# A change to a kernel

A Trainium2 kernel in raw Bass. Each change is traced through the code before it is run; then its result is given, and at the end why.

## The inputs

From the reference program:

~~~python
kernel_name = 'mk_adaln_d1_jaxref_r4_91c680'
~~~

The reference program's inputs, by name, type and shape:

~~~text
L0_attn_x: float32 [16, 512, 256]
L0_attn_Wq: float32 [512, 256]
L0_attn_Wkv_down: float32 [64, 256]
L0_attn_Wk_up: float32 [512, 64]
L0_attn_Wv_up: float32 [512, 64]
L0_attn_Wo: float32 [256, 512]
L0_ffn_Wr: float32 [256, 8]
L0_ffn_br: float32 [8]
L0_ffn_W1: float32 [8, 256, 1024]
L0_ffn_b1: float32 [8, 1024]
L0_ffn_W2: float32 [8, 1024, 256]
L0_ffn_b2: float32 [8, 256]
L0_ffn_gamma: float32 [256]
L0_ffn_beta: float32 [256]
L0_ffn_token_mask: int32 [4, 512]
L0_c: float32 [16, 256]
L0_wmod: float32 [256, 1536]
~~~

## The kernel

This version passes the check below. Parts that the changes do not touch are left out, as marked.

~~~python
# ... lines 1 to 7 stand in the diff
NB, T, D = 16, 512, 256
H, R = 8, 64
KC = D // P
TC = T // P
NT = NB * T
NCH = NT // P
E, F = 8, 1024
CAP = -(-NT * 5 // (E * 4))
BLK = 256
# ... lines 17 to 22 stand in the diff
    def done(self, ins):
        ins.then_inc(self.sem, self.step)
    def wait(self, eng, b, k):
        value = b * (self.per * self.step) + (k + 1) * self.step + self.base
        if not isinstance(value, int) or value > self.base:
            eng.wait_ge(self.sem, value)
# ... lines 29 to 37 left out
    def done(self, ins):
        ins.then_inc(self.sem, 16)
    def wait(self, eng, b):
        eng.wait_ge(self.sem, b * 8 + (16 - 8 * self.parity))
# ... lines 42 to 52 left out
def rsqrt_and_shift(dve, mv, v, y, t, nmr):
    newton = [
        lambda: dve.tensor_tensor(t, y, y, ALU.mult),
        lambda: dve.scalar_tensor_tensor(out=t, in0=t, scalar=-0.5, in1=v, op0=ALU.mult, op1=ALU.mult),
        lambda: dve.scalar_tensor_tensor(out=y, in0=t, scalar=1.5, in1=y, op0=ALU.add, op1=ALU.mult)]
    return [
        lambda: dve.tensor_scalar(v, mv[:, :, 1], EPS, None, ALU.add),
        lambda: dve.tensor_scalar(t.bitcast(U32), v.bitcast(U32), 1, None, ALU.logical_shift_right),
        lambda: dve.tensor_scalar(y.bitcast(U32), t.bitcast(U32), -1.0, float(RSQRT_SEED), ALU.mult, ALU.add),
        *newton, *newton, *newton,
        lambda: dve.scalar_tensor_tensor(out=nmr, in0=mv[:, :, 0], scalar=-1.0, in1=y, op0=ALU.mult, op1=ALU.mult)]
def build_program(nc, ap, out):
    top = ExitStack()
    with top:
        def sb(name, shape, dt=F32, ctx=top):
            return ctx.enter_context(nc.sbuf_tensor(name, shape, dt))
        def sem(name, ctx=top):
            return ctx.enter_context(nc.semaphore(name))
        PS = top.enter_context(nc.psum_tensor("PS", [P, 8, 512], F32))
# ... lines 72 to 75 left out
        m = dict(ktab_dram=ktab_dram, PS=PS, h2_dram=h2_dram, acc_dram=acc_dram, mod_dram=mod_dram)
        m["X1"] = sb("X1", [P, NCH, D])
        m["IDENT"] = sb("IDENT", [P, P])
        m["LOGITS"] = sb("LOGITS", [P, NCH, E])
        with ExitStack() as attn:
            def sba(name, shape, dt=F32):
                return sb(name, shape, dt, attn)
            for k, shape, dt in (
                    ("AH", [P, KC, H * R], F32R), ("AL", [P, KC, H * R], F32R),
                    ("DH", [P, KC, 2 * R], F32R), ("DL", [P, KC, 2 * R], F32R),
                    ("GH", [P, H // 2, D], F32R), ("GL", [P, H // 2, D], F32R),
# ... lines 87 to 93 stand in the diff
            attention(nc, ap, m, sem, sba)
        m["IDX"] = sb("IDX", [P, E * CAP // P], U32)
        m["INFO"] = sb("INFO", [1, 4 * E], I32)
        for phase in (route, experts):
# ... lines 98 to 101 left out
def setup(nc, ap, m, sem):
    PS, IDENT = m["PS"], m["IDENT"]
    with ExitStack() as ctx:
        def sb(name, shape, dt=F32):
            return ctx.enter_context(nc.sbuf_tensor(name, shape, dt))
        C = sb("C", [NB, D]); SG = sb("SG", [NB, D]); ST = sb("STc", [P, KC, NB])
        WM = sb("WM", [P, KC, 6 * D])
        WQ = sb("WQ", [R, H, D]); WK = sb("WK", [R, H, R]); WV = sb("WV", [R, H, R])
        WO = sb("WO", [P, KC, H * R]); WOT = sb("WOT", [R, H, D]); WD = sb("WD", [R, D])
# ... lines 111 to 117 left out
        silu_ps = PS[:, 0, 0:KC * NB].rearrange("p (k b) -> p k b", k=KC)
        modt_ps = PS[:, 1, 0:4 * NB].rearrange("p (j b) -> p j b", j=4)
        wdt_ps = PS[:, 2, 0:KC * R].rearrange("p (k r) -> p k r", k=KC)
        with nc.Block() as block:
            @block.sync
            def _(sp):
                sp.dma_start(C[:, :], ap["L0_c"]).then_inc(s_in, 16)
                sp.dma_start(WM[:, :, :], ap["L0_wmod"].rearrange("(k p) n -> p k n", p=P)).then_inc(s_in, 16)
                for j, name in enumerate(("L0_ffn_gamma", "L0_ffn_beta")):
                    sp.dma_start(GB[:, j, :], ap[name].partition_broadcast(NB)).then_inc(s_in, 16)
                sp.dma_start(WD[:, :], ap["L0_attn_Wkv_down"]).then_inc(s_w, 16)
                sp.dma_start(WQ[:, :, :], ap["L0_attn_Wq"].rearrange("(h d) n -> d h n", h=H)).then_inc(s_w, 16)
                sp.dma_start(WK[:, :, :], ap["L0_attn_Wk_up"].rearrange("(h d) n -> d h n", h=H)).then_inc(s_w, 16)
                sp.dma_start(WV[:, :, :], ap["L0_attn_Wv_up"].rearrange("(h d) n -> d h n", h=H)).then_inc(s_w, 16)
# ... lines 132 to 145 left out
            def _(pool):
                pool.memset(IDENT[:, :], 0.0).then_inc(s_id, 1)
                pool.wait_ge(s_id, 1)
                pool.affine_select(out=IDENT[:, :], in_=IDENT[:, :], compare_op=ALU.not_equal, fill=1.0, base=0,
                                   pattern=[[-1, P]], channel_multiplier=1).then_inc(s_id, 1)
# ... lines 151 to 158 stand in the diff
            def _(act):
                act.wait_ge(s_in, 64)
                act.activation(SG[:, :], C[:, :], ACT.Silu).then_inc(s_act, 1)
                act.wait_ge(s_pe, PE_WDT)
                for j in range(2):
                    act.activation(m["DH"][:, :, j * R:(j + 1) * R], wdt_ps, ACT.Copy).then_inc(s_act, 1)
                act.wait_ge(s_pe, PE_A)
                for k in range(KC):
                    act.activation(m["AH"][:, k, :], PS[:, 3 + k, :], ACT.Copy, scale=float(R) ** -0.5).then_inc(s_act, 1)
                act.wait_ge(s_pe, PE_WOT)
                for j in range(4):
                    act.activation(WOT[:, 2 * j:2 * j + 2, :], PS[0:R, 4 + j, :].rearrange("p (h n) -> p h n", h=2),
                                   ACT.Copy).then_inc(s_act, 1)
                for j in range(4):
                    act.wait_ge(s_pe, PE_G + j)
                    for odd in range(2):
                        act.activation(m["GH"][odd * R:(odd + 1) * R, j, :], PS[0:R, j, odd * D:(odd + 1) * D],
                                       ACT.Copy).then_inc(s_act, 1)
            SILU, DH_DONE, AH_DONE, WOT_DONE = 1, 3, 5, 9
            @block.tensor
            def _(pe):
                pe.wait_ge(s_id, 2)
                pe.wait_ge(s_act, SILU)
                for k in range(KC):
                    last = pe.transpose(silu_ps[:, k, :], SG[:, k * P:(k + 1) * P], IDENT[0:NB, 0:NB])
                last.then_inc(s_pe, 1)
                pe.wait_ge(s_dve, 1)
                for j in range(3):
                    for k in range(KC):
                        last = pe.matmul(PS[0:NB, 5 + j, :], ST[:, k, :], WM[:, k, j * 512:(j + 1) * 512],
# ... lines 189 to 196 left out
                for k in range(KC):
                    last = pe.transpose(wdt_ps[:, k, :], WD[:, k * P:(k + 1) * P], IDENT[0:R, 0:R])
                last.then_inc(s_pe, 1)
                for k in range(KC):
                    for h in range(H):
                        last = pe.matmul(PS[:, 3 + k, h * R:(h + 1) * R], WQ[:, h, k * P:(k + 1) * P], WK[:, h, :],
# ... lines 203 to 207 left out
                for h in range(H):
                    for k in range(KC):
                        last = pe.transpose(PS[0:R, 4 + h // 2, (h % 2) * D + k * P:(h % 2) * D + (k + 1) * P],
                                            WO[:, k, h * R:(h + 1) * R], IDENT[:, :])
                last.then_inc(s_pe, 1)
                pe.wait_ge(s_act, WOT_DONE)
                for h in range(H):
                    last = pe.matmul(PS[0:R, h // 2, (h % 2) * D:(h % 2 + 1) * D], WV[:, h, :], WOT[:, h, :],
# ... lines 216 to 219 left out
            def _(dve):
# ... lines 221 to 225 left out
                chain(dve.tensor_scalar(m["CA1"][:, :, :], modt_ps[:, 2:4, :], 1.0, None, ALU.add))
                for j, src in enumerate((PS[0:NB, 6, 0:D], PS[0:NB, 7, D:2 * D])):
                    sign, g = MA[:, j, :], MR[:, 4 * j, :]
                    chain(dve.tensor_scalar(sign, src, 0.0, 2.0, ALU.is_ge, ALU.mult))
                    chain(dve.tensor_scalar(sign, sign, -1.0, None, ALU.add))
                    chain(dve.tensor_tensor(g, src, sign, ALU.mult))
                    chain(dve.scalar_tensor_tensor(out=g, in0=g, scalar=0.25, in1=sign, op0=ALU.max, op1=ALU.mult))
                chain(dve.tensor_scalar(MR[:, 1, :], PS[0:NB, 7, 0:D], 1.0, None, ALU.add))
                chain(dve.tensor_copy(MR[:, 2, :], PS[0:NB, 6, D:2 * D]))
                dve.wait_ge(s_act, DH_DONE)
                for j in range(2):
                    chain(dve.tensor_tensor(m["DL"][:, :, j * R:(j + 1) * R], wdt_ps,
                                            m["DH"][:, :, j * R:(j + 1) * R].bitcast(F32), ALU.subtract))
                dve.wait_ge(s_act, AH_DONE)
                for k in range(KC):
                    chain(dve.scalar_tensor_tensor(out=m["AL"][:, k, :], in0=PS[:, 3 + k, :], scalar=float(R) ** -0.5,
                                                   in1=m["AH"][:, k, :].bitcast(F32), op0=ALU.mult,
                                                   op1=ALU.subtract))
                chain(dve.tensor_tensor(MR[:, 3, :], MR[:, 4, :], GB[:, 1, :], ALU.mult))
                dve.tensor_tensor(MR[:, 4, :], MR[:, 4, :], GB[:, 0, :], ALU.mult).then_inc(s_mr, 1)
                for j in range(4):
                    dve.wait_ge(s_act, WOT_DONE + 2 * j + 2)
                    for odd in range(2):
                        chain(dve.tensor_tensor(m["GL"][odd * R:(odd + 1) * R, j, :], PS[0:R, j, odd * D:(odd + 1) * D],
                                                m["GH"][odd * R:(odd + 1) * R, j, :].bitcast(F32), ALU.subtract))
def attention(nc, ap, m, sem, sb):
    PS, IDENT, X1, LOGITS = m["PS"], m["IDENT"], m["X1"], m["LOGITS"]
    AH, AL, DH, DL, GH, GL, WR, BR = (m[k] for k in ("AH", "AL", "DH", "DL", "GH", "GL", "WR", "BR"))
    x_rows = ap["L0_attn_x"].rearrange("b (c p) n -> p (b c) n", p=P)
    NHI, NLO = sb("NHI", [P, KC, T], F32R), sb("NLO", [P, KC, T], F32R)
    MODB = sb("MODB", [P, 4, D])
    K1, K2 = sb("K1", [P, 2, T], F32R), m["K2"]
# ... lines 258 to 266 stand in the diff
    NF = TR[:, :].rearrange("p (k n) -> p k n", k=KC)
    H2T = TR[:, :].rearrange("p (c k n) -> p c k n", c=TC, k=KC)
    YT, GATE = sb("YT", [P, 2, D]), sb("GATE", [P, 16])
# ... lines 270 to 272 left out
    def S(name, per, step=1, base=1):
        streams.append(Stream(sem(name), per, step, base))
        return streams[-1]
# ... lines 276 to 284 stand in the diff
    s_norm = [S("norm1", NORM_OPS), S("norm2", NORM_OPS)]
    s_hmul, s_hadd, s_gbb, s_nlo = S("hmul", TC), S("hadd", TC), S("gbb", TC), S("nlo", KC)
    s_xin = m["s_xin"]
    s_modin = [PairStream(sem(f"modin{j}"), j) for j in range(2)]
    s_mdma, s_h2out = S("mdma", H, 16), S("h2out", 2, 16)
    def st_bank(n):
# ... lines 291 to 314 stand in the diff
        return not isinstance(b, int) or 0 <= b < NB
    def job_bank(job):
        return PS[:, 6 + banks[job], :]
    def wait_job_bank(eng, b, job):
        at = ORDER.index(job) - 1
        while True:
            kind, idx, off = ORDER[at % len(ORDER)]
# ... lines 322 to 324 left out
            if banks[kind, idx, off] == banks[job] and exists(bb):
                stream, each = FREED[kind]
# ... lines 327 to 329 left out
    def unit(b, n):
        return b + n // UNITS, n % UNITS
# ... lines 332 to 339 left out
    with nc.Block() as block:
        @block.sync
        def _(sp):
# ... lines 343 to 345 left out
            def body(b, par):
                if not (isinstance(b, int) and b == -2) and exists(b + 3):
# ... lines 348 to 350 left out
                for n in range(UNITS):
                    if n % 4 == 3:
                        tb, h = unit(b, n + 5)
                        h = h // TC
# ... lines 355 to 360 stand in the diff
                        sp.dma_start(MODB[:, :, :], m["mod_dram"][bass.ds(row, 1), 0:4, :].rearrange("a j n -> (a j) n").partition_broadcast(P)
                                     ).then_inc(s_modin[par].sem, 16)
            batches(sp, body)
        @block.gpsimd
        def _(pool):
# ... lines 366 to 371 stand in the diff
                            s_nhi.wait(pool, jb, idx)
# ... lines 373 to 384 stand in the diff
                            c = (n - 18) // 2
                            if n % 2 == 0:
                                s_xn2.wait(pool, pb, c)
                                s_hmul.done(pool.tensor_tensor(H2[:, c, :], H2[:, c, :], MODB[:, 1, :], ALU.mult))
                            else:
                                s_hmul.wait(pool, pb, c)
                                s_hadd.done(pool.tensor_tensor(H2[:, c, :], H2[:, c, :], MODB[:, 2, :], ALU.add))
                        if 26 <= n < 30:
                            c = n - 26
                            x = X1[:, bass.ds(pb * TC + c, 1), :].rearrange("p c n -> p (c n)")
                            s_gbb.done(pool.tensor_tensor(x, x, MODB[:, 3, :], ALU.add))
            batches(pool, body)
        @block.scalar
        def _(act):
            def body(b, par):
                for n in range(UNITS):
                    tb, u = unit(b, n + 1)
# ... lines 402 to 408 stand in the diff
                        if not exists(jb):
                            continue
                        bank = job_bank(job)
                        jp = (par + off) % 2
                        if kind == "mrow":
                            s_mt.wait(act, jb, idx)
                            s_mdma.wait(act, jb, idx - 2)
                            s_mrow.done(act.activation(MROW[:, idx % 2, :], bank[0:TC, 0:P], ACT.Copy))
                        elif kind == "q":
# ... lines 418 to 426 stand in the diff
                            s_latc.done(act.activation(K1[0:R, jp, :], bank[0:R, :], ACT.Copy))
                            s_vt.wait(act, jb - 1, 0)
                            s_latc.done(act.activation(LTF[:, :], bank, ACT.Copy))
                            s_latc.wait(act, jb, 0)
                            s_latc.done(act.activation(K2[0:R, jp, :], K1[0:R, jp, :].bitcast(F32), ACT.Copy))
# ... lines 432 to 439 stand in the diff
                            s_lg.wait(act, jb - 3, 0)
                            s_nf.done(act.activation(NF[:, idx, :], bank, ACT.Identity,
                                                     bias=m["SA"][:, idx, bass.ds(jb, 1)], scale=m["CA1"][:, idx, bass.ds(jb, 1)]))
                        elif kind == "h2t":
                            s_h2t.wait(act, jb, idx)
                            s_lg.wait(act, jb - 1, 0)
                            if exists(jb + 2):
                                s_nlo.wait(act, jb + 2, KC - 1)
                            s_h2c.done(act.activation(H2T[:, idx, :, :], bank[:, 0:D].rearrange("p (k n) -> p k n", k=KC),
                                                      ACT.Copy))
                    if n == 30 and exists(b - 1):
                        row = snap(act, (b - 1) * T)
                        s_hadd.wait(act, b - 1, TC - 1)
                        for dram in (m["h2_dram"], m["acc_dram"]):
                            rows = dram[bass.ds(row, T), :].rearrange("(c p) n -> p c n", p=P)
                            s_h2out.done(act.dma_start(rows, H2[:, :, :]))
                    if n < 4 and exists(b + 1):
# ... lines 457 to 459 left out
                        s_xn1.done(act.activation(XN1[:, c, :], X1[:, bass.ds((b + 1) * TC + c, 1), :].rearrange("p c n -> p (c n)"),
                                                  ACT.Identity, scale=norm[0]["y"][:, c:c + 1], bias=norm[0]["nmr"][:, c:c + 1]))
                    if n in (17, 18) and exists(b - 1):
                        for c in (2 * n - 34, 2 * n - 33):
                            s_norm[1].wait(act, b - 1, NORM_OPS - 1)
                            s_h2out.wait(act, b - 2, 1)
# ... lines 466 to 477 stand in the diff
        def _(dve):
            def gate(which, c):
                dve.memset(GATE[:, which * 8 + c:which * 8 + c + 1], 0.0)
# ... lines 481 to 495 left out
            def norm_scale(which, nb):
# ... lines 497 to 503 left out
                    pending.append(go)
                for k, issue in enumerate(rsqrt_and_shift(dve, w["mv"][:, :, :], *(w[x][:, :] for x in ("v", "y", "t", "nmr")))):
                    queue(2 * TC + k, issue)
# ... lines 507 to 531 stand in the diff
                    normalise(b, n, 0)
                    step()
                    for job in [x for x in ORDER if (at_slot(x) + LAG[x[0]]) % UNITS == n]:
                        kind, idx, off = job
                        jb = b + off - (at_slot(job) + LAG[kind]) // UNITS
                        if not exists(jb):
                            continue
                        bank = job_bank(job)
# ... lines 540 to 547 stand in the diff
                            s_modin[pp].wait(dve, jb)
                            s_proj.wait(dve, jb, idx)
                            s_x1.wait(dve, jb, idx - 1)
                            s_y.done(dve.tensor_tensor(YT[:, idx % 2, :], bank[:, 0:D], MODB[:, 0, :], ALU.mult))
                            s_y.wait(dve, jb, idx)
                            x = X1[:, bass.ds(jb * TC + idx, 1), :].rearrange("p c n -> p (c n)")
                            s_x1.done(dve.tensor_tensor(x, YT[:, idx % 2, :], x, ALU.add))
                            s_x1.wait(dve, jb, idx)
                            norm_stats(1, jb, idx)
                        elif kind == "n1t":
                            s_nf.wait(dve, jb, idx)
                            s_q.wait(dve, jb - 1, 3)
                            s_nhi.done(dve.tensor_copy(NHI[:, idx, :], NF[:, idx, :]))
# ... lines 561 to 566 stand in the diff
                                LOGITS[:, bass.ds(jb * TC, TC), :], bank[:, 0:TC * E].rearrange("p (c e) -> p c e", c=TC),
                                BR[:, :].unsqueeze(1).broadcast_to([P, TC, E]), ALU.add))
                    step()
                    tb, u = unit(b, n + AHEAD)
                    if exists(tb):
                        h, c = u // TC, u % TC
                        s_mx.wait(dve, tb, u)
                        if c == 0:
                            s_mt.wait(dve, tb, h - 2)
                        s_mred.done(dve.tensor_reduce(NMAX[:, h % 2, c:c + 1], mx_bank(u), AX.X, ALU.max, negate=True))
                    normalise(b, n, 1)
                    step()
                    if n in (18, 20, 22, 24) and exists(nb):
# ... lines 580 to 582 left out
                    if n == 26 and exists(nb):
                        norm_scale(0, nb)
                    if n == 13 and exists(pb):
# ... lines 586 to 588 left out
        @block.tensor
        def _(pe):
            def body(b, par):
                for n in range(UNITS):
# ... lines 593 to 601 stand in the diff
                        s_st.done(pe.matmul(st_bank(u), K2[:, kp, keys], Q2[:, h, :], start=False, stop=True))
                    tb, u = unit(b, n + AHEAD)
                    if exists(tb):
# ... lines 605 to 611 stand in the diff
                        kind, idx, off = job
                        jb = b + off
                        if not exists(jb):
                            continue
                        wait_job_bank(pe, b, job)
                        bank = job_bank(job)
                        jp = (par + off) % 2
                        if kind == "mrow":
                            s_mred.wait(pe, jb, TC * idx + TC - 1)
                            s_mt.done(pe.transpose(bank[0:TC, 0:P], NMAX[:, idx % 2, :], IDENT[:, :]))
                        elif kind == "q":
                            s_nhi.wait(pe, jb, KC - 1)
                            s_nlo.wait(pe, jb, KC - 1)
                            cols = slice(2 * idx * R, 2 * (idx + 1) * R)
                            for k in range(KC):
                                last = hi_lo_matmul(pe, bank, (AH[:, k, cols], AL[:, k, cols]),
                                                    (NHI[:, k, :], NLO[:, k, :]), k == 0, k == KC - 1)
                            s_q.done(last)
                        elif kind == "lat":
                            s_nhi.wait(pe, jb, KC - 1)
                            s_nlo.wait(pe, jb, KC - 1)
                            for k in range(KC):
                                last = hi_lo_matmul(pe, bank, (DH[:, k, :], DL[:, k, :]),
# ... lines 635 to 641 stand in the diff
                        elif kind == "n1t":
                            s_xn1.wait(pe, jb, TC - 1)
# ... lines 644 to 649 stand in the diff
                            rows = slice(idx * P, (idx + 1) * P)
                            for p in range(H // 2):
                                last = hi_lo_matmul(pe, bank[:, 0:D], (XH[:, p, rows], XL[:, p, rows]),
                                                    (GH[:, p, :], GL[:, p, :]), p == 0, p == H // 2 - 1)
                            s_proj.done(last)
                        elif kind == "h2t":
                            s_hadd.wait(pe, jb, idx)
                            for k in range(KC):
                                last = pe.transpose(bank[:, k * P:(k + 1) * P], H2[:, idx, k * P:(k + 1) * P], IDENT[:, :])
                            s_h2t.done(last)
                        elif kind == "lg":
                            s_h2c.wait(pe, jb, TC - 1)
                            for c in range(TC):
                                for k in range(KC):
# ... lines 664 to 677 stand in the diff
    NS = NCH // TC
    BIG = 127 * P
    SLOTC = E * CAP // P
    NDIG = 15
# ... lines 682 to 687 left out
    KT, JUNK, GT, EQT, SEL, SCAN, DST, ZT = (sb(x, [P, T]) for x in ("KT", "JUNK", "GT", "EQT", "SEL", "SCAN", "DST", "ZT"))
    DIFF, DIFM = sb("DIFF", [P, P], I32), sb("DIFM", [P, P], I32)
    SAME, LOWER, ONES = sb("SAME", [P, P]), sb("LOWER", [P, P]), sb("ONES", [P, P])
    DIGU, DIGF = sb("DIGU", [P, NDIG + 1, 4], U32), sb("DIGF", [P, NDIG])
    CAND, CNTS = sb("CAND", [P, 2, 4], U32), sb("CNTS", [P, 4])
    PASS, DIG = sb("PASS", [P, 3]), sb("DIG", [P, 1], U32)
# ... lines 694 to 696 left out
    DI, AI, BI = (sb(x, [P, 2 * NCH], U32) for x in ("DI", "AI", "BI"))
# ... lines 698 to 704 left out
    s_pool, s_dve, s_exp, s_key, s_tab = (sem(x) for x in ("s_rpool", "s_rdve", "s_rexp", "s_rkey", "s_rtab"))
# ... lines 706 to 709 left out
    kt_ps = PS[:, 0, :]
    cnt_ps, off_ps, tot_ps = PS[:, 1, 0:3], PS[:, 2, 0:1], PS[:, 3, 0:1]
    dt_ps = PS[:, 4, :]
    list_ps, nb_ps = PS[:, 5, 0:SLOTC], PS[:, 6, 0:E]
    def by_expert(x):
        return x.unsqueeze(2).broadcast_to([P, NCH, E])
    with nc.Block() as block:
        @block.gpsimd
        def _(pool):
# ... lines 719 to 731 left out
            for d in range(NDIG):
                for v in range(1, 4):
                    pool.memset(DIGU[:, d, v:v + 1], v << (2 * (NDIG - 1 - d))).then_inc(s_pool, 1)
                pool.memset(DIGF[:, d:d + 1], float(1 << (2 * (NDIG - 1 - d)))).then_inc(s_pool, 1)
# ... lines 736 to 741 left out
            with pool.Fori(0, STEPS // 2) as i:
                for par in range(2):
                    j = i * 2 + par
                    pool.wait_ge(s_oe, j + 1)
                    pool.tensor_tensor(OA[:, par, :, :], OE[:, par, :, :],
                                       tok[:, bass.ds(j * RING, RING)].unsqueeze(2).broadcast_to([P, RING, SLOTC]),
                                       ALU.mult).then_inc(s_oa, 1)
        @block.scalar
        def _(act):
            act.wait_ge(s_dd, 1)
            act.activation(EX[:, :], DEN[:, :], ACT.Exp).then_inc(s_exp, 1)
            act.wait_ge(s_kt, 1)
            act.activation(KT[:, :], kt_ps, ACT.Copy).then_inc(s_exp, 1)
# ... lines 755 to 764 left out
        def _(pe):
            pe.wait_ge(s_key, TC)
            for q in range(TC):
                last = pe.transpose(kt_ps[:, q * P:(q + 1) * P], KEY[:, q, :, :].rearrange("p c e -> p (c e)"), IDENT[:, :])
# ... lines 769 to 780 left out
            for q in range(TC):
                last = pe.transpose(dt_ps[:, q * P:(q + 1) * P], DST[:, q * P:(q + 1) * P], IDENT[:, :])
# ... lines 783 to 796 left out
        def _(dve):
# ... lines 798 to 803 left out
            link(dve.tensor_scalar(DIFM[:, :], DIFF[:, :], E - 1, None, ALU.bitwise_and))
            link(dve.tensor_scalar(SAME[:, :], DIFM[:, :], 0.0, None, ALU.is_equal))
            link(dve.scalar_tensor_tensor(out=LOWER[:, :], in0=DIFF[:, :], scalar=float(P), in1=SAME[:, :],
                                          op0=ALU.is_gt, op1=ALU.mult))
            rank8 = RANK8[:, :].unsqueeze(1).broadcast_to([P, NCH, E])
            link(dve.tensor_reduce(M1[:, :], LOGITS[:, :, :], AX.X, ALU.max))
            link(dve.tensor_tensor(EQ[:, :, :], LOGITS[:, :, :], by_expert(M1[:, :]), ALU.is_equal))
            link(dve.tensor_tensor(EQ[:, :, :], EQ[:, :, :], rank8, ALU.mult))
            link(dve.tensor_reduce(I1[:, :], EQ[:, :, :], AX.X, ALU.max))
            link(dve.tensor_tensor(OH1[:, :, :], rank8, by_expert(I1[:, :]), ALU.is_equal))
            link(dve.scalar_tensor_tensor(out=L2[:, :, :], in0=OH1[:, :, :], scalar=-3.0e38, in1=LOGITS[:, :, :],
                                          op0=ALU.mult, op1=ALU.add))
            link(dve.tensor_reduce(M2[:, :], L2[:, :, :], AX.X, ALU.max))
            link(dve.tensor_tensor(DEN[:, :], M2[:, :], M1[:, :], ALU.subtract))
            dve.sem_inc(s_dd, 1)
            link(dve.tensor_tensor(EQ[:, :, :], L2[:, :, :], by_expert(M2[:, :]), ALU.is_equal))
            link(dve.tensor_tensor(EQ[:, :, :], EQ[:, :, :], rank8, ALU.mult))
            link(dve.tensor_reduce(I2[:, :], EQ[:, :, :], AX.X, ALU.max))
            link(dve.tensor_tensor(OH2[:, :, :], rank8, by_expert(I2[:, :]), ALU.is_equal))
            dve.wait_ge(s_exp, 1)
            link(dve.tensor_scalar(DEN[:, :], EX[:, :], 1.0, None, ALU.add))
# ... lines 825 to 830 left out
            for q in range(TC):
                dve.scalar_tensor_tensor(out=KEY[:, q, :, :], in0=EQ[:, q::TC, :], scalar=-1.0, in1=OH1[:, q::TC, :],
                                         op0=ALU.add, op1=ALU.add).then_inc(s_key, 1)
            dve.wait_ge(s_pool, POOL_CONSTS)
            dve.tensor_copy(CAND[:, 0, :].bitcast(F32), DIGU[:, 0, :].bitcast(F32)).then_inc(s_db, 1)
            dve.wait_ge(s_exp, 2)
            def digit(d, par):
# ... lines 838 to 842 left out
                dve.tensor_scalar(PASS[:, :], cnt_ps, float(CAP), DIGF[:, bass.ds(d, 1)], ALU.is_ge, ALU.mult).then_inc(s_ab, 1)
                dve.wait_ge(s_ab, d * 2 + 1)
                dve.scalar_tensor_tensor(out=DIG[:, :], in0=PASS[:, 0:1], scalar=PASS[:, 1:2], in1=PASS[:, 2:3],
                                         op0=ALU.add, op1=ALU.add).then_inc(s_ab, 1)
# ... lines 847 to 918 left out
def experts(nc, ap, m, sem, sb):
    PS, IDENT, IDX, INFO = m["PS"], m["IDENT"], m["IDX"], m["INFO"]
    FC, BT = F // P, BLK // P
# ... lines 922 to 933 left out
    def S(name, per, step=1, base=1):
        streams.append(Stream(sem(name), per, step, base))
        return streams[-1]
# ... lines 937 to 941 left out
    s_xh, s_xl, s_gelu, s_hh, s_hl, s_y = S("fxh", KC), S("fxl", KC), S("fgelu", FC), S("fhh", FC), S("fhl", FC), S("fy", BT)
    s_init, s_b, s_b1t, s_b1 = sem("finit"), sem("fb"), sem("fb1t"), sem("fb1")
    xt_bank = PS[:, 0, :]
    xt = xt_bank.rearrange("p (k n) -> p k n", k=KC)
# ... lines 946 to 960 left out
    with nc.Block() as blk:
# ... lines 962 to 975 left out
        def _(pool):
# ... lines 977 to 983 left out
            def scatter(g):
                s_y.wait(pool, g, -1)
# ... lines 986 to 1019 left out
        def _(act):
# ... lines 1021 to 1032 left out
            act.activation(B1[:, :], xt_bank[:, 0:E * FC], ACT.Copy).then_inc(s_b1, 1)
# ... lines 1034 to 1036 left out
        def _(dve):
# ... lines 1038 to 1042 left out
            def block(e, a, g, k):
# ... lines 1044 to 1051 left out
                s_y.wait(dve, g, -1)
# ... lines 1053 to 1073 left out
        def _(pe):
            def block(e, a, g, k):
# ... lines 1076 to 1091 left out
                def mm2(f):
                    if f == 0:
                        s_w2l.wait(pe, a, 0)
                        s_y.wait(pe, g, -1)
# ... lines 1096 to 1107 left out
            pe.transpose(xt_bank[:, 0:E * FC], B1R[:, :], IDENT[0:E * FC, 0:E * FC]).then_inc(s_b1t, 1)
            pe.wait_ge(s_b1, 1)
            each(pe, None, block)
def last_norm(nc, out, m, sem, sb):
# ... lines 1112 to 1119 left out
    def S(name, per, step=1, base=1):
        return Stream(sem(name), per, step, base)
# ... lines 1122 to 1129 left out
    with nc.Block() as block:
# ... lines 1131 to 1147 left out
        def _(dve):
# ... lines 1149 to 1167 left out
            def scale(i, par):
# ... lines 1169 to 1205 left out
def kernel(**inputs):
# ... lines 1207 to 1211 left out
    for name, value in inputs.items():
        arrays[f"in_{name}"] = np.ascontiguousarray(value)
        aps[name] = nc.dram_tensor(f"in_{name}", arrays[f"in_{name}"].shape, mybir.dt.from_np(arrays[f"in_{name}"].dtype),
                                   kind="ExternalInput").ap()
# ... lines 1216 to 1218 left out
~~~

## The check

Each version is built for the chip and then run in the instruction-level simulator with its race detector on. The run must end, and the outputs must be finite and agree with the reference within bounds. A version can fail by a data race, a semaphore race, a deadlock, NaN or inf, wrong values, a read of memory that it has not written, or a refusal by the build. The simulator fills memory that was never written with NaN and refuses most reads of bytes that still belong to an earlier tile.

## Change 1, to the kernel above

~~~diff
--- before.py
+++ after.py
@@ -1,7 +1,7 @@
 from contextlib import ExitStack
 import concourse.bass as bass
 from concourse import mybir
-F32, F32R = mybir.dt.float32, mybir.dt.float32r
+F32, F32R, F16 = mybir.dt.float32, mybir.dt.float32r, mybir.dt.float16
 U32, I32 = mybir.dt.uint32, mybir.dt.int32
 ALU, ACT, AX = mybir.AluOpType, mybir.ActivationFunctionType, mybir.AxisListType
 P = 128
@@ -17,6 +17,10 @@
 EPS = 1e-5
 UNITS = H * TC
 RSQRT_SEED, RSQRT_OPS = 0x5F3759DF, 13
+EXP_BITS, ONE_BIT = 0x7F800000, 1 << 23
+P_SHIFT = 6.9375
+TOP = 12
+VW = 2 * R + 2
 class Stream:
     def __init__(self, sem, per, step, base):
         self.sem, self.per, self.step, self.base = sem, per, step, base
@@ -87,7 +91,7 @@
                     ("WR", [P, KC, E], F32), ("BR", [P, E], F32),
                     ("SA", [P, KC, NB], F32), ("CA1", [P, KC, NB], F32),
                     ("K2", [P, 2, T], F32R), ("Q2", [P, H, T], F32R),
-                    ("V1", [P, 2, TC, 2 * R], F32)):
+                    ("V1", [P, 2, TC, VW], F16)):
                 m[k] = sba(k, shape, dt)
             m["s_xin"] = [PairStream(sem(f"xin{j}"), j) for j in range(2)]
             setup(nc, ap, m, sem)
@@ -151,8 +155,9 @@
                 pool.memset(ZERO[:, :], 0.0).then_inc(s_id, 1)
                 pool.wait_ge(s_id, 3)
                 K2, Q2, V1 = (m[x] for x in ("K2", "Q2", "V1"))
-                for i, (part, value) in enumerate(((K2[R:P, :, :].bitcast(F32), 0.0), (K2[R:R + 1, :, :].bitcast(F32), 1.0),
-                                                   (Q2[R:P, :, :].bitcast(F32), 0.0), (V1[:, :, :, R:2 * R], 1.0))):
+                for i, (part, value) in enumerate(((K2[R:P, :, :].bitcast(F32), 0.0), (K2[R:R + 2, :, :].bitcast(F32), P_SHIFT),
+                                                   (K2[R:R + 1, :, :].bitcast(F32), 1.0), (Q2[R:P, :, :].bitcast(F32), 0.0),
+                                                   (Q2[R:R + 2, :, :].bitcast(F32), 1.0), (V1[:, :, :, :], 1.0))):
                     pool.memset(part, value).then_inc(s_const, 1)
                     pool.wait_ge(s_const, i + 1)
             @block.scalar
@@ -258,9 +263,9 @@
     V1 = m["V1"]
     Q1, Q2 = sb("Q1", [P, H, T], F32R), m["Q2"]
     NMAX, MROW = sb("NMAX", [P, 2, TC]), sb("MROW", [TC, 2, P], F32R)
-    PF = sb("PF", [P, 4, T])
-    RECT, RDEN = sb("RECT", [R, T]), sb("RDEN", [R, T // 32])
-    XF = sb("XF", [P, 2, T])
+    PF, PH, PL = sb("PF", [P, 4, T]), sb("PH", [P, 4, T], F16), sb("PL", [P, 4, T], F16)
+    XS, RDEN, XQ = sb("XS", [P, TC, R]), sb("RDEN", [P, TC]), sb("XQ", [P, 2, TC, 2 * R])
+    VMX, VEX, VSC, VINV = sb("VMX", [P, 1]), sb("VEX", [P, 1]), sb("VSC", [P, 1]), sb("VINV", [P, 2])
     XH, XL = sb("XH", [P, H // 2, T], F32R), sb("XL", [P, H // 2, T], F32R)
     XN1, LTF, H2 = sb("XN1", [P, TC, D]), sb("LTF", [P, T]), sb("H2", [P, TC, D])
     TR = sb("TR", [P, KC * T])
@@ -276,9 +281,12 @@
     s_st, s_mx, s_pv = S("st", UNITS), S("mx", UNITS), S("pv", UNITS)
     s_mt, s_q, s_proj, s_n1t, s_lat, s_vt, s_h2t, s_lg = (
         S("mt", H), S("q", 4), S("proj", TC), S("n1t", KC), S("lat", 1), S("vt", 1), S("h2t", TC), S("lg", 1))
-    s_exp, s_qhi, s_latc, s_v, s_nf = S("exp", UNITS), S("qhi", 16), S("latc", 3), S("vv", 1), S("nf", KC)
+    s_xt = S("xt", H // 2)
+    s_ph, s_pf, s_pl, s_qhi = S("ph", UNITS), S("pf", UNITS), S("pl", UNITS), S("qhi", H)
+    s_qdup = [S(f"qdup{j}", H // 2, 16) for j in range(2)]
+    s_latc, s_vhi, s_vlo, s_lsc, s_nf = S("latc", 3), S("vhi", 1), S("vlo", 1), S("lsc", 6), S("nf", KC)
     s_xn1, s_xn2, s_h2c, s_xhi, s_mrow = S("xn1", TC), S("xn2", TC), S("h2c", TC), S("xhi", H // 2), S("mrow", H)
-    s_mred, s_x, s_qlo, s_nhi, s_klo = S("mred", UNITS), S("x", 4 * H), S("qlo", 8), S("nhi", KC), S("klo", 1)
+    s_mred, s_x, s_qlo, s_nhi, s_klo = S("mred", UNITS), S("x", 3 * H), S("qlo", 8), S("nhi", KC), S("klo", 1)
     s_y, s_x1, s_lgc = S("y", TC), S("x1", TC), S("lgc", 1)
     s_xlo = S("xlo", H // 2)
     NORM_OPS = 2 * TC + RSQRT_OPS
@@ -291,24 +299,24 @@
         return PS[:, n % 2, :]
     def mx_bank(n):
         return PS[:, 2 + n % 2, :]
-    def pv_bank(h):
-        return PS[:, 4 + h % 2, :]
+    pv_blocks = PS[:, 4:6, :].rearrange("p b (k n) -> p (b k) n", k=2)
     AHEAD = 10
-    JOBS = {3: [("mrow", 2, 0)], 5: [("n1t", 0, 1)], 6: [("proj", 0, -1)], 7: [("mrow", 3, 0)], 8: [("proj", 1, -1)],
+    JOBS = {3: [("mrow", 2, 0), ("xt", 3, -1)], 5: [("n1t", 0, 1)], 6: [("proj", 0, -1)], 7: [("mrow", 3, 0)], 8: [("proj", 1, -1)],
             9: [("n1t", 1, 1)], 10: [("proj", 2, -1)], 11: [("mrow", 4, 0)], 12: [("proj", 3, -1)],
-            13: [("lat", 0, 1)], 15: [("mrow", 5, 0)], 16: [("q", 0, 1)], 19: [("mrow", 6, 0), ("q", 1, 1)],
+            13: [("lat", 0, 1)], 14: [("xt", 0, 0)], 15: [("mrow", 5, 0)], 16: [("q", 0, 1)], 18: [("q", 1, 1)],
+            19: [("mrow", 6, 0)], 20: [("xt", 1, 0)],
             22: [("h2t", 0, -1)], 23: [("mrow", 7, 0), ("h2t", 1, -1)], 24: [("q", 2, 1)], 26: [("h2t", 2, -1)],
-            27: [("mrow", 0, 1)], 28: [("h2t", 3, -1)], 29: [("vt", 0, 1), ("lg", 0, -1)],
+            27: [("mrow", 0, 1), ("xt", 2, 0)], 28: [("h2t", 3, -1)], 29: [("vt", 0, 1), ("lg", 0, -1)],
             31: [("mrow", 1, 1), ("q", 3, 1)]}
     ORDER = [j for n in range(UNITS) for j in JOBS.get(n, [])]
-    LAG = {"mrow": 1, "proj": 1, "q": 2, "n1t": 1, "lat": 2, "vt": 1, "lg": 1, "h2t": 0}
+    LAG = {"mrow": 0, "xt": 1, "proj": 1, "q": 1, "n1t": 1, "lat": 1, "vt": 1, "lg": 1, "h2t": 0}
     banks, free = {}, [-1, -1]
     for n, jobs in sorted(JOBS.items()):
         for job in jobs:
             banks[job] = min(x for x in (0, 1) if free[x] <= n)
             free[banks[job]] = n + LAG[job[0]] + 1
-    FREED = {"mrow": (s_mrow, 1), "proj": (s_y, 1), "q": (s_qlo, 2), "n1t": (s_nf, 1), "lat": (s_klo, 1),
-             "vt": (s_v, 1), "h2t": (s_h2c, 1), "lg": (s_lgc, 1)}
+    FREED = {"mrow": (s_mrow, 1), "proj": (s_y, 1), "xt": (s_xlo, 1), "q": (s_qlo, 2), "n1t": (s_nf, 1), "lat": (s_klo, 1),
+             "vt": (s_vlo, 1), "h2t": (s_h2c, 1), "lg": (s_lgc, 1)}
     def at_slot(job):
         return next(n for n, jobs in JOBS.items() if job in jobs)
     def exists(b):
@@ -355,6 +363,13 @@
                         if exists(tb):
                             s_mrow.wait(sp, tb, h)
                             s_mdma.done(sp.dma_start(Q2[R:R + 1, h, :].bitcast(F32), MROW[:, h % 2, :].bitcast(F32)))
+                    for job in JOBS.get(n, []):
+                        if job[0] == "q" and exists(b + job[2]):
+                            for odd in range(2):
+                                h = 2 * job[1] + odd
+                                s_qhi.wait(sp, b + job[2], h)
+                                s_qdup[odd].done(sp.dma_start(Q1[(1 - odd) * R:(2 - odd) * R, h, :].bitcast(F32),
+                                                         Q1[odd * R:(odd + 1) * R, h, :].bitcast(F32)))
                     if n == 31 and exists(b):
                         row = snap(sp, b + 0)
                         s_gbb.wait(sp, b - 1, TC - 1)
@@ -366,6 +381,11 @@
             start(pool, streams)
             def body(b, par):
                 for n in range(UNITS):
+                    tb, u = unit(b, n + 1)
+                    if exists(tb):
+                        s_pf.wait(pool, tb, u)
+                        s_pv.wait(pool, tb, u - 4)
+                        s_pl.done(pool.tensor_tensor(PL[:, u % 4, :], PF[:, u % 4, :], PH[:, u % 4, :], ALU.subtract))
                     for job in [x for x in ORDER if x[0] == "n1t" and (at_slot(x) + LAG["n1t"]) % UNITS == n]:
                         idx, jb = job[1], b + job[2]
                         if exists(jb):
@@ -373,12 +393,6 @@
                             s_q.wait(pool, jb - 1, 3)
                             s_nlo.done(pool.tensor_tensor(NLO[:, idx, :], NF[:, idx, :], NHI[:, idx, :].bitcast(F32),
                                                           ALU.subtract))
-                    if n % 8 == 5:
-                        xb, p = (b, n // 8 - 1) if n > 5 else (b - 1, 3)
-                        if exists(xb):
-                            s_xhi.wait(pool, xb, p)
-                            s_proj.wait(pool, xb - 1, TC - 1)
-                            s_xlo.done(pool.tensor_tensor(XL[:, p, :], XF[:, p % 2, :], XH[:, p, :].bitcast(F32), ALU.subtract))
                     pb, pp = b - 1, 1 - par
                     if exists(pb):
                         if 18 <= n < 26:
@@ -402,7 +416,9 @@
                     if exists(tb):
                         s_st.wait(act, tb, u)
                         s_pv.wait(act, tb, u - 4)
-                        s_exp.done(act.activation(PF[:, u % 4, :], st_bank(u), ACT.Exp))
+                        s_ph.done(act.activation(PH[:, u % 4, :], st_bank(u), ACT.Exp))
+                        s_pl.wait(act, tb, u - 4)
+                        s_pf.done(act.activation(PF[:, u % 4, :], st_bank(u), ACT.Exp))
                     for job in JOBS.get(n, []):
                         kind, idx, off = job
                         jb = b + off
@@ -418,9 +434,9 @@
                             s_q.wait(act, jb, idx)
                             s_st.wait(act, jb - 1, 8 * idx + 7)
                             for odd in range(2):
-                                for half in range(2):
-                                    s_qhi.done(act.activation(Q1[half * R:(half + 1) * R, 2 * idx + odd, :],
-                                                              bank[odd * R:(odd + 1) * R, :], ACT.Copy))
+                                s_qdup[odd].wait(act, jb, idx - 1)
+                                s_qhi.done(act.activation(Q1[odd * R:(odd + 1) * R, 2 * idx + odd, :],
+                                                          bank[odd * R:(odd + 1) * R, :], ACT.Copy))
                         elif kind == "lat":
                             s_lat.wait(act, jb, 0)
                             s_st.wait(act, jb - 2, UNITS - 1)
@@ -432,8 +448,12 @@
                         elif kind == "vt":
                             s_vt.wait(act, jb, 0)
                             s_pv.wait(act, jb - 2, UNITS - 1)
-                            s_v.done(act.activation(V1[:, jp, :, 0:R],
+                            s_vhi.done(act.activation(V1[:, jp, :, R:2 * R],
                                                       bank.rearrange("p (c r) -> p c r", c=TC)[:, :, 0:R], ACT.Copy))
+                        elif kind == "xt":
+                            s_xt.wait(act, jb, idx)
+                            s_proj.wait(act, jb - 1, TC - 1)
+                            s_xhi.done(act.activation(XH[:, idx, :], bank, ACT.Copy, scale=VINV[:, jp:jp + 1]))
                         elif kind == "n1t":
                             s_n1t.wait(act, jb, idx)
                             s_nlo.wait(act, jb - 1, idx)
@@ -466,12 +486,6 @@
                             s_h2t.wait(act, b - 2, TC - 1)
                             s_xn2.done(act.activation(H2[:, c, :], X1[:, bass.ds((b - 1) * TC + c, 1), :].rearrange("p c n -> p (c n)"),
                                                       ACT.Identity, scale=norm[1]["y"][:, c:c + 1], bias=norm[1]["nmr"][:, c:c + 1]))
-                    if n % 8 == 4:
-                        xb, p = (b, n // 8 - 1) if n > 4 else (b - 1, 3)
-                        if exists(xb):
-                            s_x.wait(act, xb, 4 * (2 * p + 1) + 3)
-                            s_proj.wait(act, xb - 1, TC - 1)
-                            s_xhi.done(act.activation(XH[:, p, :], XF[:, p % 2, :], ACT.Copy))
             batches(act, body)
             s_h2out.wait(act, NB - 1, 1)
         @block.vector
@@ -507,25 +521,21 @@
             def normalise(b, n, place):
                 xb, h = (b, (n - 5) // 4) if n >= 5 else (b - 1, H - 1)
                 part = (n - 1) % 4
-                if n == 0 or not exists(xb):
+                if n == 0 or not exists(xb) or place:
                     return
-                bank, p, odd = pv_bank(h), h // 2, h % 2
-                if (part, place) == (0, 1):
+                p, odd = h // 2, h % 2
+                if part == 0:
                     s_pv.wait(dve, xb, TC * h + TC - 1)
-                    s_x.wait(dve, xb, 4 * h - 1)
-                    s_x.done(dve.transpose(RECT[:, :], bank[R:P, :]))
-                elif (part, place) == (1, 0):
-                    s_x.wait(dve, xb, 4 * h)
-                    s_x.done(dve.reciprocal(RDEN[:, :], RECT[:, :].rearrange("p (g j) -> p g j", j=32)[:, :, 0]))
-                elif (part, place) == (1, 1):
-                    s_x.wait(dve, xb, 4 * h + 1)
-                    s_x.done(dve.transpose(RECT[:, :], RDEN[:, :].unsqueeze(2).broadcast_to([R, T // 32, 32])))
-                elif (part, place) == (2, 0):
-                    s_x.wait(dve, xb, 4 * h + 2)
+                    s_x.wait(dve, xb, 3 * h - 1)
+                    s_x.done(dve.tensor_reduce(XS[:, :, :], pv_blocks[:, :, 0:2 * R].rearrange("p k (j r) -> p k r j", j=2),
+                                               AX.X, ALU.add))
+                    s_x.done(dve.reciprocal(RDEN[:, :], pv_blocks[:, :, 2 * R]))
+                elif part == 1:
+                    s_x.wait(dve, xb, 3 * h + 1)
                     if odd == 0:
-                        s_xhi.wait(dve, xb, p - 2)
-                        s_xlo.wait(dve, xb, p - 2)
-                    s_x.done(dve.tensor_tensor(XF[odd * R:(odd + 1) * R, p % 2, :], bank[0:R, :], RECT[:, :], ALU.mult))
+                        s_xt.wait(dve, xb, p - 2)
+                    s_x.done(dve.tensor_tensor(XQ[:, p % 2, :, odd * R:(odd + 1) * R], XS[:, :, :],
+                                               RDEN[:, :].unsqueeze(2).broadcast_to([P, TC, R]), ALU.mult))
             def body(b, par):
                 pb, pp, nb = b - 1, 1 - par, b + 2
                 for n in range(UNITS):
@@ -540,8 +550,8 @@
                         jp = (par + off + (at_slot(job) + LAG[kind]) // UNITS) % 2
                         if kind == "q":
                             for odd in range(2):
-                                s_qhi.wait(dve, jb, 4 * idx + 2 * odd + 1)
                                 h = 2 * idx + odd
+                                s_qhi.wait(dve, jb, h)
                                 s_qlo.done(dve.tensor_tensor(Q2[0:R, h, :], bank[odd * R:(odd + 1) * R, :],
                                                              Q1[odd * R:(odd + 1) * R, h, :].bitcast(F32), ALU.subtract))
                         elif kind == "proj":
@@ -561,6 +571,29 @@
                         elif kind == "lat":
                             s_latc.wait(dve, jb, 1)
                             s_klo.done(dve.tensor_tensor(K1[R:P, jp, :], bank[R:P, :], K1[0:R, jp, :].bitcast(F32), ALU.subtract))
+                            s_lsc.done(dve.tensor_reduce(VMX[:, :], LTF[:, :], AX.X, ALU.max, apply_absolute_value=True))
+                            s_lsc.wait(dve, jb, 0)
+                            s_lsc.done(dve.tensor_scalar(VMX[:, :], VMX[:, :], 2.0 ** -60, None, ALU.max))
+                            s_lsc.wait(dve, jb, 1)
+                            s_lsc.done(dve.tensor_scalar(VEX[:, :].bitcast(U32), VMX[:, :].bitcast(U32), EXP_BITS, None,
+                                                         ALU.bitwise_and))
+                            s_lsc.wait(dve, jb, 2)
+                            s_lsc.done(dve.tensor_scalar(VSC[:, :].bitcast(U32), VEX[:, :].bitcast(U32), -1.0,
+                                                         float((254 + TOP) * ONE_BIT), ALU.mult, ALU.add))
+                            s_xhi.wait(dve, jb - 2, H // 2 - 1)
+                            s_lsc.done(dve.tensor_scalar(VINV[:, jp:jp + 1].bitcast(U32), VEX[:, :].bitcast(U32),
+                                                         float(-TOP * ONE_BIT), None, ALU.add))
+                            s_lsc.wait(dve, jb, 3)
+                            s_lsc.done(dve.tensor_scalar(LTF[:, :], LTF[:, :], VSC[:, :], None, ALU.mult))
+                        elif kind == "vt":
+                            s_vhi.wait(dve, jb, 0)
+                            s_vlo.done(dve.tensor_tensor(V1[:, jp, :, 0:R], bank.rearrange("p (c r) -> p c r", c=TC)[:, :, 0:R],
+                                                         V1[:, jp, :, R:2 * R], ALU.subtract))
+                        elif kind == "xt":
+                            s_xhi.wait(dve, jb, idx)
+                            s_lsc.wait(dve, jb, 4)
+                            s_xlo.done(dve.scalar_tensor_tensor(out=XL[:, idx, :], in0=bank, scalar=VINV[:, jp:jp + 1],
+                                                                in1=XH[:, idx, :].bitcast(F32), op0=ALU.mult, op1=ALU.subtract))
                         elif kind == "lg":
                             s_lg.wait(dve, jb, idx)
                             s_lgc.done(dve.tensor_tensor(
@@ -593,9 +626,10 @@
                     tb, u = unit(b, n + 1)
                     if exists(tb):
                         h, c, kp = u // TC, u % TC, (par + (n + 1) // UNITS) % 2
-                        s_exp.wait(pe, tb, u - 2)
+                        s_pf.wait(pe, tb, u - 2)
                         if c == 0:
                             s_mdma.wait(pe, tb, h)
+                            s_qdup[h % 2].wait(pe, tb, h // 2)
                             s_qlo.wait(pe, tb, h)
                         keys = slice(c * P, (c + 1) * P)
                         pe.matmul(st_bank(u), K1[:, kp, keys], Q1[:, h, :], start=True, stop=False)
@@ -605,7 +639,7 @@
                         h, c, kp = u // TC, u % TC, (par + (n + AHEAD) // UNITS) % 2
                         s_mred.wait(pe, tb, u - 2)
                         if c == 0:
-                            s_qlo.wait(pe, tb, h)
+                            s_qdup[h % 2].wait(pe, tb, h // 2)
                             s_klo.wait(pe, tb, 0)
                         s_mx.done(pe.matmul(mx_bank(u), Q1[:, h, c * P:(c + 1) * P], K1[:, kp, :], start=True, stop=True))
                     for job in JOBS.get(n, []):
@@ -635,7 +669,7 @@
                                                     (NHI[:, k, :], NLO[:, k, :]), k == 0, k == KC - 1)
                             s_lat.done(last)
                         elif kind == "vt":
-                            s_latc.wait(pe, jb, 2)
+                            s_lsc.wait(pe, jb, 5)
                             for c in range(TC):
                                 last = pe.transpose(bank[:, c * P:(c + 1) * P], LTF[:, c * P:(c + 1) * P], IDENT[:, :])
                             s_vt.done(last)
@@ -644,6 +678,11 @@
                             for c in range(TC):
                                 last = pe.transpose(bank[:, c * P:(c + 1) * P], XN1[:, c, idx * P:(idx + 1) * P], IDENT[:, :])
                             s_n1t.done(last)
+                        elif kind == "xt":
+                            s_x.wait(pe, jb, 3 * (2 * idx + 1) + 2)
+                            for c in range(TC):
+                                last = pe.transpose(bank[:, c * P:(c + 1) * P], XQ[:, idx % 2, c, :], IDENT[:, :])
+                            s_xt.done(last)
                         elif kind == "proj":
                             s_xhi.wait(pe, jb, 3)
                             s_xlo.wait(pe, jb, 3)
@@ -664,14 +703,23 @@
                                     last = pe.matmul(bank[:, c * E:(c + 1) * E], H2T[:, c, k, :], WR[:, k, :],
                                                      start=(k == 0), stop=(k == KC - 1))
                             s_lg.done(last)
-                    tb, u = unit(b, n - 1)
-                    if exists(tb):
-                        h, c, vp = u // TC, u % TC, (par + (n - 1) // UNITS) % 2
-                        if c == 0:
-                            s_x.wait(pe, tb, 4 * (h - 2) + 3)
-                            s_v.wait(pe, tb, 0)
-                        s_exp.wait(pe, tb, u)
-                        s_pv.done(pe.matmul(pv_bank(h), V1[:, vp, c, :], PF[:, u % 4, :], start=(c == 0), stop=(c == TC - 1)))
+                    for late in ((), (2,), (2, 1), (1,))[(n - 1) % TC]:
+                        tb, u = unit(b, n - late)
+                        if exists(tb):
+                            h, c, vp = u // TC, u % TC, (par + (n - late) // UNITS) % 2
+                            if c == 0:
+                                s_x.wait(pe, tb, 3 * (h - 1) + 1)
+                                s_vlo.wait(pe, tb, 0)
+                            s_ph.wait(pe, tb, u)
+                            for k in range(TC):
+                                pe.matmul(pv_blocks[:, k, 0:2 * R + 1], PH[:, u % 4, k * P:(k + 1) * P], V1[:, vp, c, 0:2 * R + 1],
+                                          start=(c == 0 and k % 2 == 0), stop=False, skip_group_check=True)
+                            s_pl.wait(pe, tb, u)
+                            for k in range(TC):
+                                last = pe.matmul(pv_blocks[:, k, 0:2 * R + 1], PL[:, u % 4, k * P:(k + 1) * P],
+                                                 V1[:, vp, c, 0:2 * R + 1], start=False, stop=(c == TC - 1 and k % 2 == 1),
+                                                 skip_group_check=True)
+                            s_pv.done(last)
             batches(pe, body)
 def route(nc, ap, m, sem, sb):
     PS, IDENT, LOGITS = m["PS"], m["IDENT"], m["LOGITS"]
~~~

### Trace

1. The diff in order.
- Constants: `F16`, `EXP_BITS`, `ONE_BIT`, `P_SHIFT`, `TOP`, `VW = 130`.
- `V1` becomes fp16 `[P,2,4,130]`.
- Setup memsets: `K2` row 64 = 1.0 and row 65 = 6.9375, `Q2` rows 64-65 = 1.0, all of `V1` = 1.0.
- New buffers `PH`, `PL`, `XS`, `XQ`, `VMX`, `VEX`, `VSC`, `VINV`. `RECT` and `XF` go.
- Semaphores: `exp` and `vv` go. `xt`, `ph`, `pf`, `pl`, `qdup0/1`, `vhi`, `vlo`, `lsc` come. `x` is 3 per head, `qhi` 8.
- `pv_blocks`: banks 4-5 as four 256-column blocks. `JOBS`, `LAG` and `FREED` change.
- SP: DMAs duplicate the `Q1` halves. Pool: `PL` is added and `XL` leaves.
- ACT: two exponentials, half as many `Q1` copies, `xt`.
- DVE: new `normalise`, scaling of `LTF`, V low part, `XL`.
- PE: changed waits, `xt` transposes, swapped PV operands.

2. Job banks by hand (index into 6+x). Slot 3: mrow2→0 (free at 4), xt3→1 (5). 5: n1t0→0 (7). 6: proj0→1 (8). 7: mrow3→0. 8: proj1→0 (10). 9: n1t1→1 (11). 10: proj2→0. 11: mrow4→1. 12: proj3→0 (14). 13: lat→1 (15). 14: xt0→0 (16). 15: mrow5→1. 16: q0→0 (18). 18: q1→0 (20). 19: mrow6→1. 20: xt1→0 (22). 22: h2t0→0. 23: mrow7→0, h2t1→1. 24: q2→0. 26: h2t2→0. 27: mrow0→0, xt2→1. 28: h2t3→0. 29: vt→0, lg→1. 31: mrow1→0, q3→1 (33, which is slot 1 of the next batch). The `min` always has a candidate, and `FREED` names the last reader of each kind.

3. PV schedule. `late` gives n=2: u0; n=3: u1, u2; n=4: u3; n=5: none; n=6: u4; and n=0 handles u=31 of b-1. Every unit appears once, in order. `normalise` reads head h at n=4h+5 after `s_pv.wait(4h+3)`, issued at n=4h+4. PE at n=4h+6 waits `3 * (h - 1) + 1`, the previous head's reciprocal. For h=0 this is index -2, the previous batch's 22 = 3*7+1. The single accumulator pair is therefore guarded.

4. Do two blocks in one bank spoil each other? `start=(c == 0 and k % 2 == 0)`: k=0 clears bank 4, k=1 overwrites because its bits are clear, and k=2, 3 do the same in bank 5. The Trainium skill's PSUM page states this: the first matmul's flag clears the whole bank, and later disjoint columns overwrite once. `PL` then adds. The output is 128 queries × 129 columns, 516 B in a 1024 B block.

5. PF/PH/PL ring. ACT writes `PH[u%4]` after `s_pv(u-4)`. That matmul waited `s_pl(u-4)`, so Pool's read of `PH` is over. `PF` is written after `s_pl(u-4)`, and `PL` after `s_pv(u-4)`. Pool reads `PH` having waited only on `s_pf`, whose instruction is issued after the `PH` write on ACT. Does that cover it? The skill calls the ScalarE queue strict FIFO, so the later exponential's completion follows the earlier one's. The same fact covers PE's reuse of the `st` bank after `s_pf(u-2)`.

6. `vt` used to wait `s_latc(jb,2)`, which also covered `K2[0:R]`. It now waits `s_lsc(5)`, behind `s_latc(1)` only. The first `st` of jb waits `s_qdup` ← `s_qhi`, an ACT copy issued after the `K2` copy (slot 16 after 13). FIFO completion closes this as well.

7. Q duplication. ACT writes the half `odd*R`, SP waits `s_qhi(h)` and copies it to the other half, and both PE readers wait `s_qdup[h%2](h//2)`. Two DMAs sharing a semaphore? `s_qdup[odd].wait(act, jb, idx - 1)` precedes the copy that enables the next, so one is in flight per semaphore. Old readers: `s_st(jb-1, 8*idx+7)`. q3 at slot 31 waits st 31, issued at n=30. `s_qlo` waits `qhi(h)`. While DVE reads bank rows 0-63, ACT reads rows 64-127, different quadrants.

8. `LTF` scale chain. `lsc` indices: abs-max 0, floor 1, mask 2, VSC 3, VINV 4, product 5; the waits 0, 1, 2, 3 match each same-engine read. VSC = (266-E)<<23 and VINV = (E-12)<<23 are exact as fp32 integers. Their product is 1, and V reaches at most 2^13, within fp16. The floor 2^-60 keeps E ≥ 67. Rows 64-127 of the latent are duplicates through `DH`, so `VINV` fits both halves of the transposed heads. Reuse of VINV column jp waits `s_xhi(jb-2, 3)`; DVE's own reads are earlier than the abs-max (lsc 0), which DVE has waited for. ACT's read follows the chain lsc5 → vt → vlo → pv → x → xt.

9. Numbers. The score is s - max + 6.9375, so exp is about 1030 at most, inside fp16. The ones column is index 128, untouched by the writes to 0:64 and 64:128. The denominator carries the same shift, so it cancels. hi plus lo carries about 22 bits. PL on PF's rounding error is small and finite. Row 64 of `Q2` is overwritten by the MROW DMA, while row 65 stays 1.0.

10. `XQ`: the mult of head 2i+1 comes at n=8i+10, that is 10, 18, 26, 34, and xt sits at 14, 20, 27, 35. WAR is by `s_xt(p-2)`. `XS` rewrite waits `3h-1`. `XH` waits `s_proj(jb-1, 3)`, and `XL` follows `s_xhi`. DVE parity for q3: slot 32, off 1, jb=b, jp=(par+1+1)%2=par, correct.

11. Deadlock? Pool slot n handles unit n+1, and PE consumes it at n+2 or n+3. SP at slot 31 waits `mrow1` first, then q3's copies, then gbb (Pool n=29). PE needs q3's duplicate only at the next n=14. DVE n=14 needs xhi3 from ACT slot 3. Every wait points to an earlier slot or to an earlier place in the same slot.

12. Operand rules. Pool touches only SBUF. DVE reads one PSUM input per instruction. Both PV matmul operands are fp16, with 129 ≤ 512 columns. `activation(..., ACT.Copy, scale=VINV[...])` uses a pointer scale with Copy. The skill allows per-partition scale pointers and notes special Copy operand handling without forbidding this, so some build risk is left.

13. Space: X1, IDENT and LOGITS 68096; the listed attention tables 41344; the rest of attention about 88200. The total is near 198 KB against about 212,800 B, which fits.

14. Weighing. No printed wait is missing. The riskiest new access is Pool's read of `PH` under `s_pf` alone, closed by ACT's in-order completion; next comes the `Copy` with a pointer scale. The forecast is that the check would be passed.

Verdict before the run: it passes the check (chance of passing: 79 in 100).

### Result

The version passed the check. It also gave the right result on a Trainium2 chip.

## Why change 1 passed

A near version failed with a semaphore race:

~~~text
SemaphoreRace: PE (I-6123) waits for semaphore $127 qdup >= 17, which can be met by SP (I-273) (incremented it to 17) and also by SP (I-275) (incremented it to 33): on hardware the wait may pass after either.
~~~

From that version to this one:

~~~diff
--- before.py
+++ after.py
@@ -283,5 +283,6 @@
         S("mt", H), S("q", 4), S("proj", TC), S("n1t", KC), S("lat", 1), S("vt", 1), S("h2t", TC), S("lg", 1))
     s_xt = S("xt", H // 2)
-    s_ph, s_pf, s_pl, s_qhi, s_qdup = S("ph", UNITS), S("pf", UNITS), S("pl", UNITS), S("qhi", H), S("qdup", H, 16)
+    s_ph, s_pf, s_pl, s_qhi = S("ph", UNITS), S("pf", UNITS), S("pl", UNITS), S("qhi", H)
+    s_qdup = [S(f"qdup{j}", H // 2, 16) for j in range(2)]
     s_latc, s_vhi, s_vlo, s_lsc, s_nf = S("latc", 3), S("vhi", 1), S("vlo", 1), S("lsc", 6), S("nf", KC)
     s_xn1, s_xn2, s_h2c, s_xhi, s_mrow = S("xn1", TC), S("xn2", TC), S("h2c", TC), S("xhi", H // 2), S("mrow", H)
@@ -368,5 +369,5 @@
                                 h = 2 * job[1] + odd
                                 s_qhi.wait(sp, b + job[2], h)
-                                s_qdup.done(sp.dma_start(Q1[(1 - odd) * R:(2 - odd) * R, h, :].bitcast(F32),
+                                s_qdup[odd].done(sp.dma_start(Q1[(1 - odd) * R:(2 - odd) * R, h, :].bitcast(F32),
                                                          Q1[odd * R:(odd + 1) * R, h, :].bitcast(F32)))
                     if n == 31 and exists(b):
@@ -434,4 +435,5 @@
                             s_st.wait(act, jb - 1, 8 * idx + 7)
                             for odd in range(2):
+                                s_qdup[odd].wait(act, jb, idx - 1)
                                 s_qhi.done(act.activation(Q1[odd * R:(odd + 1) * R, 2 * idx + odd, :],
                                                           bank[odd * R:(odd + 1) * R, :], ACT.Copy))
@@ -628,5 +630,5 @@
                         if c == 0:
                             s_mdma.wait(pe, tb, h)
-                            s_qdup.wait(pe, tb, h)
+                            s_qdup[h % 2].wait(pe, tb, h // 2)
                             s_qlo.wait(pe, tb, h)
                         keys = slice(c * P, (c + 1) * P)
@@ -638,5 +640,5 @@
                         s_mred.wait(pe, tb, u - 2)
                         if c == 0:
-                            s_qdup.wait(pe, tb, h)
+                            s_qdup[h % 2].wait(pe, tb, h // 2)
                             s_klo.wait(pe, tb, 0)
                         s_mx.done(pe.matmul(mx_bank(u), Q1[:, h, c * P:(c + 1) * P], K1[:, kp, :], start=True, stop=True))
~~~

The place most easily broken is the new copy of each `Q1` half by DMA. For one `q` job SP issues two DMAs, for heads 2*idx and 2*idx+1.

In the near version both incremented one `qdup`. With base 1 the first head's wait is for 17. The message says that `qdup >= 17` can be met by I-273, which took it to 17, and by I-275, which took it to 33. The Trainium skill's DMA page gives the chip's reason: a DMA's 16 increments come from engines that finish independently, so a second DMA on the same semaphore can fill the first one's count while its data is still landing.

Here `s_qdup = [S(f"qdup{j}", H // 2, 16) for j in range(2)]` gives even and odd heads a semaphore each. `s_qdup[odd].wait(act, jb, idx - 1)` stands before the ACT copy whose `s_qhi` releases SP's next DMA of that parity. So each semaphore has one DMA in flight, and PE's `s_qdup[h % 2].wait(pe, tb, h // 2)` has one possible source. The rule that decides comes from the message and that page. The split and the ACT wait came together; either alone was not run.

The trace in hindsight. The forecast was right. Step 7 decided it: it asked whether two DMAs share a semaphore and closed the question with the ACT wait.

Step 3 has one false place: "PE at n=4h+6 waits `3 * (h - 1) + 1`". Head h starts at n=4h+2 with that wait; at n=4h+6 PE starts head h+1 and waits for 3h+1. The guard it names still holds.

Steps 5 and 6 infer completion order from the page's words "strict FIFO"; the passing check accepts the `PH` read under `s_pf`, and the chip run gave the right result. The doubt in step 12, `ACT.Copy` with a pointer scale, is settled: it builds and gives right values.

To carry over. When a change adds DMAs that signal a counted semaphore, check for every wait that a DMA on that semaphore which the wait does not count cannot be issued until the wait has passed or the DMAs it counts have completed. Where two are issued back to back and a wait counts only the first, look for separate semaphores and for a wait that orders reuse of each.
